# Assigning the high half of the W split to one engine, and the place of the score matmuls in the tensor engine's step

A Trainium2 kernel in raw Bass, reviewed for correctness before it was run.

## The reference

~~~python
import numpy as np
import jax
import jax.numpy as jnp
def _softmax(x, axis=-1):
    return jax.nn.softmax(x, axis=axis)
def _gelu(x):
    return jax.nn.gelu(x, approximate=True)
def _silu(x):
    return jax.nn.silu(x)
def _sigmoid(x):
    return jax.nn.sigmoid(x)
def _layernorm(x, axis=-1, eps=1e-05):
    m = jnp.mean(x, axis=axis, keepdims=True)
    v = jnp.var(x, axis=axis, keepdims=True)
    return (x - m) / jnp.sqrt(v + eps)
def _scatter_add(tgt, idx, src, axis=0):
    return tgt.at[idx].add(src)
def _segment_sum(src, seg, n):
    return jax.ops.segment_sum(src, seg, n)
kernel_name = 'mk_rec_standalone_d1_rec_r8_cd14e1'
def setup_inputs(seed: int=0):
    np.random.seed(seed)
    _w = jnp.asarray
    def _rec_inputs():
        import jax
        import jax.numpy as jnp
        _rk = jax.random.key(seed)
        r_F = -7.10856e-05 + 0.999911 * jax.random.normal(jax.random.fold_in(_rk, 1), (2048, 64, 128), jnp.float32)
        return r_F
    r_F = _rec_inputs()
    def _L0_rec_setup():
        import jax, jax.numpy as jnp
        import numpy as np
        B, NF, D = (1024, 64, 128)
        key = jax.random.key(seed)
        k1, k2, k3, k4 = jax.random.split(key, 4)
        F = jax.random.normal(k1, (B, NF, D), dtype=jnp.float32)
        W = jax.random.normal(k2, (NF, NF, D), dtype=jnp.float32) * 0.05
        K_w = jax.random.normal(k3, (D, D), dtype=jnp.float32) * (1.0 / np.sqrt(D))
        Q_w = jax.random.normal(k4, (D, D), dtype=jnp.float32) * (1.0 / np.sqrt(D))
        return {'F': F, 'W': W, 'K_w': K_w, 'Q_w': Q_w}
    _L0_rec_all = _L0_rec_setup()
    _L0_rec_in = {k: v for k, v in _L0_rec_all.items() if k in ('W', 'K_w', 'Q_w')}
    del _L0_rec_all
    return {'r_F': r_F, 'L0_rec_W': _L0_rec_in['W'], 'L0_rec_K_w': _L0_rec_in['K_w'], 'L0_rec_Q_w': _L0_rec_in['Q_w']}
def reference(r_F, L0_rec_W, L0_rec_K_w, L0_rec_Q_w):
    import jax
    import jax.numpy as jnp
    def _L0_rec_ref(F, W, K_w, Q_w):
        import jax, jax.numpy as jnp
        import numpy as np
        B, NF, D = (1024, 64, 128)
        Kf = jnp.einsum('bjd,ed->bje', F, K_w)
        S = jnp.einsum('bid,bjd->bij', F, Kf)
        out = jnp.einsum('bij,ijd->bid', S, W)
        out = out + jnp.einsum('bid,ed->bie', F, Q_w)
        return out
    y = _L0_rec_ref(r_F, L0_rec_W, L0_rec_K_w, L0_rec_Q_w)
    return y
_drawn_inputs = setup_inputs
def setup_inputs(seed=0):
    import zlib
    import numpy as np
    out = dict(_drawn_inputs(seed))
    spreads = {}
    factors = {}
    for name, (base, spread) in spreads.items():
        noise = np.random.default_rng([zlib.crc32(name.encode()), seed]).standard_normal(out[name].shape)
        drawn = base * np.exp(spread * noise) if base else spread * noise
        out[name] = jnp.asarray(drawn.astype(out[name].dtype))
    for name, factor in factors.items():
        out[name] = (out[name] * factor).astype(out[name].dtype)
    return out
~~~

## The kernel before

This version passed the check below.

~~~python
from contextlib import ExitStack
import concourse.bass as bass
from concourse import mybir
F32 = mybir.dt.float32
F32R = mybir.dt.float32r
ALU = mybir.AluOpType
COPY = mybir.ActivationFunctionType.Copy
P = 128
D = 128
N = 64
B = 2048
TILES = B // P
CB = 8
CHUNK = CB * N
STEPS = P // CB
IR = N // STEPS
FRONT = TILES * STEPS
PAIR = 2 * N
GROUP = 8
GROUPS = FRONT // GROUP
LAG = STEPS // GROUP
LOADS = 4
OBUF = 2
WPIECES = STEPS
WROWS = N // WPIECES
def build(nc, f_t, k_t, q_t, w, out):
    with ExitStack() as ctx:
        def sbuf(name, shape, dt=F32):
            return ctx.enter_context(nc.sbuf_tensor(name, shape, dt))
        def psum(name, shape):
            return ctx.enter_context(nc.psum_tensor(name, shape, F32))
        def sem(name):
            return ctx.enter_context(nc.semaphore(name))
        f_ring = sbuf("f_ring", [D, LOADS * 2, CHUNK])
        f_hi = sbuf("f_hi", [D, CHUNK], F32R)
        f_lo = sbuf("f_lo", [D, CHUNK], F32R)
        kf = sbuf("kf", [D, 2, CHUNK])
        s_t = sbuf("s_t", [P, N, 2 * P], F32R)
        f_q = sbuf("f_q", [D, N, 2 * P])
        w_hl = sbuf("w_hl", [P, N, 2 * D], F32R)
        k_raw = sbuf("k_raw", [D, D])
        k_hi = sbuf("k_hi", [D, D], F32R)
        k_lo = sbuf("k_lo", [D, D], F32R)
        q_sb = sbuf("q_sb", [D, D])
        o_sb = sbuf("o_sb", [P, OBUF, IR * D])
        w_raw = f_q[:, :, P:2 * P]
        kf_ps = psum("kf_ps", [D, 2, CHUNK])
        s_ps = psum("s_ps", [P, 2, CB // 2, PAIR])
        o_ps = psum("o_ps", [P, 2, IR, 2 * D])
        f_in = [sem(f"f_in{n}") for n in range(LOADS)]
        k_in, q_in = sem("k_in"), sem("q_in")
        w_in = [sem(f"w_in{n}") for n in range(WPIECES)]
        o_stored = [sem(f"o_stored{n}") for n in range(OBUF)]
        tail_stored = [sem(f"tail_stored{n}") for n in range(GROUP)]
        k_split = sem("k_split")
        fhi_done = sem("fhi_done")
        flo_done = sem("flo_done")
        kf_done = sem("kf_done")
        kf_copied = sem("kf_copied")
        s_done = sem("s_done")
        shi_done = sem("shi_done")
        slo_done = sem("slo_done")
        fq_done = sem("fq_done")
        whi_even = sem("whi_even")
        whi_odd = sem("whi_odd")
        wlo_done = sem("wlo_done")
        o_done = sem("o_done")
        ohi_done = sem("ohi_done")
        out_done = sem("out_done")
        def arrived(eng, g, r):
            turn = (g - r) // GROUP if isinstance(g, int) else (g - r) >> 3
            eng.wait_ge(f_in[r // 2], turn * 16 + 16)
        def o_buffer(h, r):
            if isinstance(h, int) and h >= FRONT - STEPS:
                return f_ring[:, r, :].rearrange("p (i d) -> p i d", i=IR), tail_stored[r]
            return o_sb[:, r % OBUF, :].rearrange("p (i d) -> p i d", i=IR), o_stored[r % OBUF]
        def pieces(g):
            return [n for n in ([0, 1] if g == 0 else [g + 1]) if n < WPIECES]
        def wait(eng, semaphore, count):
            if not (isinstance(count, int) and count <= 0):
                eng.wait_ge(semaphore, count)
        def groups(eng, step):
            def one(j):
                base = j * GROUP
                col = (j % 4) * (GROUP * CB) if isinstance(j, int) else (j & 3) * (GROUP * CB)
                static = isinstance(j, int)
                for r in range(GROUP):
                    step(j, base, r, col, not static or j < GROUPS, not static or j >= LAG)
            for j in range(LAG + 1):
                one(j)
            with nc.Fori(LAG + 1, GROUPS - 1, engines=[eng.engine], hint_back_edge=True) as j:
                one(j)
            for j in range(GROUPS - 1, GROUPS + LAG):
                one(j)
        block = ctx.enter_context(nc.Block())
        @block.sync
        def _(sp):
            w_jid = w.rearrange("i j d -> j i d")
            def load_f(m, slot):
                sp.dma_start(f_ring[:, 2 * slot:2 * slot + 2, :],
                             f_t[bass.ds(m, 1), :, :, :].rearrange("o d c n -> (o d) c n")
                             ).then_inc(f_in[slot], 16)
            def load_w(n):
                rows = slice(n * WROWS, (n + 1) * WROWS)
                for half in range(2):
                    sp.dma_start(w_raw[half * N:(half + 1) * N, rows, :], w_jid[:, rows, :]
                                 ).then_inc(w_in[n], 16)
            def store(tile, i0, r, h):
                sp.wait_ge(out_done, h + 3)
                dst = out[bass.ds(tile * P, P), bass.ds(i0, IR), :]
                rows, stored = o_buffer(h, r)
                sp.dma_start(dst, rows).then_inc(stored, 16)
            load_f(0, 0)
            sp.dma_start(k_raw[:, :], k_t).then_inc(k_in, 16)
            for m in range(1, LOADS - 1):
                load_f(m, m)
            load_w(0)
            load_w(1)
            load_w(2)
            sp.dma_start(q_sb[:, :], q_t).then_inc(q_in, 16)
            def step(j, base, r, col, front, back):
                static = isinstance(j, int)
                if r % 2 == 0 and not (static and base + r + 6 >= FRONT):
                    wait(sp, s_done, base + r)
                    wait(sp, fq_done, base + r)
                    load_f(j * 4 + (r + 6) // 2, (r // 2 + 3) % LOADS)
                if static and base + r + 3 < WPIECES:
                    load_w(base + r + 3)
                if static:
                    h = base + r - STEPS - 1
                    if h >= 0:
                        store(h // STEPS, (h % STEPS) * IR, h % GROUP, h)
                elif r == 0:
                    store((j - LAG - 1) >> 1, ((j - LAG - 1) & 1) * (GROUP * IR) + (GROUP - 1) * IR,
                          GROUP - 1, base - STEPS - 1)
                else:
                    store((j - LAG) >> 1, ((j - LAG) & 1) * (GROUP * IR) + (r - 1) * IR,
                          r - 1, base + (r - 1 - STEPS))
            groups(sp, step)
            store(TILES - 1, (STEPS - 1) * IR, GROUP - 1, FRONT - 1)
            for n in range(OBUF):
                sp.wait_ge(o_stored[n], 16 * ((FRONT - STEPS) // OBUF))
            for n in range(GROUP):
                sp.wait_ge(tail_stored[n], 16 * (STEPS // GROUP))
        @block.scalar
        def _(act):
            def split_f(g, r):
                arrived(act, g, r)
                wait(act, kf_done, g)
                nc.scalar.activation(f_hi[:, :], f_ring[:, r, :], COPY).then_inc(fhi_done, 1)
            def copy_kf(g, r):
                act.wait_ge(kf_done, g + 1)
                wait(act, s_done, g - 1)
                nc.scalar.activation(kf[:, r % 2, :], kf_ps[:, r % 2, :], COPY).then_inc(kf_copied, 1)
            def store_s_hi(g, r, col):
                act.wait_ge(s_done, g + 1)
                for half in range(2):
                    rows = slice(half * N, (half + 1) * N)
                    ins = nc.scalar.activation(
                        s_t[rows, :, bass.ds(col + (r * CB + 4 * half), 4)],
                        s_ps[rows, r % 2, :, rows].rearrange("p k i -> p i k"), COPY)
                ins.then_inc(shi_done, 1)
            def copy_out_hi(h, r):
                act.wait_ge(o_done, h + 1)
                rows, stored = o_buffer(h, r)
                if stored in o_stored:
                    wait(act, stored, (h - r % OBUF) * (16 // OBUF))
                elif h < FRONT - STEPS + GROUP:
                    act.wait_ge(s_done, FRONT)
                    act.wait_ge(fq_done, FRONT)
                else:
                    act.wait_ge(stored, 16)
                nc.scalar.activation(rows, o_ps[:, r % 2, :, 0:D], COPY).then_inc(ohi_done, 1)
            act.wait_ge(k_in, 16)
            nc.scalar.activation(k_hi[:, :], k_raw[:, :], COPY).then_inc(k_split, 1)
            split_f(0, 0)
            copy_kf(0, 0)
            split_f(1, 1)
            def step(j, base, r, col, front, back):
                static = isinstance(j, int)
                g = base + r
                if back and not (static and g == STEPS):
                    copy_out_hi(base + (r - STEPS - 1), (r - 1) % GROUP)
                if front and not (static and g + 2 >= FRONT):
                    split_f(base + (r + 2), (r + 2) % GROUP)
                if front and not (static and g + 1 >= FRONT):
                    copy_kf(base + (r + 1), (r + 1) % GROUP)
                if front:
                    if r == 0:
                        wait(act, o_done, base - STEPS)
                    store_s_hi(g, r, col)
                for n in pieces(g) if static else []:
                    if n % 2 == 1:
                        continue
                    rows = slice(n * WROWS, (n + 1) * WROWS)
                    act.wait_ge(w_in[n], 32)
                    nc.scalar.activation(w_hl[:, rows, 0:D], w_raw[:, rows, :], COPY).then_inc(whi_even, 1)
            groups(act, step)
            copy_out_hi(FRONT - 1, GROUP - 1)
        @block.vector
        def _(dve):
            def split_f(g, r):
                dve.wait_ge(fhi_done, g + 1)
                wait(dve, kf_done, g)
                nc.vector.tensor_tensor(f_lo[:, :], f_ring[:, r, :], f_hi[:, :].bitcast(F32),
                                        ALU.subtract).then_inc(flo_done, 1)
            def store_s_lo(g, r, col):
                dve.wait_ge(shi_done, g + 1)
                for half in range(2):
                    rows = slice(half * N, (half + 1) * N)
                    other = slice((1 - half) * N, (2 - half) * N)
                    cols = bass.ds(col + (r * CB + 4 * half), 4)
                    ins = nc.vector.tensor_tensor(
                        s_t[other, :, cols],
                        s_ps[rows, r % 2, :, rows].rearrange("p k i -> p i k"),
                        s_t[rows, :, cols].bitcast(F32), ALU.subtract)
                ins.then_inc(slo_done, 1)
            def sum_out(h, r):
                dve.wait_ge(ohi_done, h + 1)
                rows, _ = o_buffer(h, r)
                nc.vector.tensor_tensor(rows, o_ps[:, r % 2, :, D:2 * D], rows,
                                        ALU.add).then_inc(out_done, 1)
            dve.sem_inc(out_done, 2)
            dve.wait_ge(k_split, 1)
            nc.vector.tensor_tensor(k_lo[:, :], k_raw[:, :], k_hi[:, :].bitcast(F32),
                                    ALU.subtract).then_inc(k_split, 1)
            split_f(0, 0)
            split_f(1, 1)
            def step(j, base, r, col, front, back):
                static = isinstance(j, int)
                g = base + r
                if back and not (static and g == STEPS):
                    sum_out(base + (r - STEPS - 1), (r - 1) % GROUP)
                if front and not (static and g + 2 >= FRONT):
                    split_f(base + (r + 2), (r + 2) % GROUP)
                if front:
                    store_s_lo(g, r, col)
                for n in pieces(g) if static else []:
                    rows = slice(n * WROWS, (n + 1) * WROWS)
                    if n % 2 == 1:
                        dve.wait_ge(w_in[n], 32)
                        nc.vector.tensor_copy(w_hl[:, rows, 0:D], w_raw[:, rows, :]
                                              ).then_inc(whi_odd, 1)
                        dve.wait_ge(whi_odd, n // 2 + 1)
                    else:
                        dve.wait_ge(whi_even, n // 2 + 1)
                    nc.vector.tensor_tensor(w_hl[:, rows, D:2 * D], w_raw[:, rows, :],
                                            w_hl[:, rows, 0:D].bitcast(F32),
                                            ALU.subtract).then_inc(wlo_done, 1)
            groups(dve, step)
            sum_out(FRONT - 1, GROUP - 1)
        @block.gpsimd
        def _(pool):
            def copy_fq(g, r, col):
                arrived(pool, g, r)
                nc.gpsimd.tensor_copy(
                    f_q[:, :, bass.ds(col + r * CB, CB)].rearrange("d i (h k) -> d i h k", h=2),
                    f_ring[:, r, :].rearrange("d (k h i) -> d i h k", k=4, h=2)).then_inc(fq_done, 1)
            def step(j, base, r, col, front, back):
                static = isinstance(j, int)
                g = base + r
                if front:
                    if static and g == STEPS:
                        pool.wait_ge(wlo_done, WPIECES)
                    if r == 0:
                        wait(pool, o_done, base - STEPS)
                    copy_fq(g, r, col)
            groups(pool, step)
        @block.tensor
        def _(pe):
            def project(g, n):
                pe.wait_ge(flo_done, g + 1)
                wait(pe, kf_copied, g - 1)
                dst = kf_ps[:, n % 2, :]
                nc.tensor.matmul(dst, k_hi[:, :], f_hi[:, :], start=True, stop=False)
                nc.tensor.matmul(dst, k_hi[:, :], f_lo[:, :], start=False, stop=False)
                nc.tensor.matmul(dst, k_lo[:, :], f_hi[:, :], start=False, stop=True
                                 ).then_inc(kf_done, 1)
            def scores(g, n):
                pe.wait_ge(kf_copied, g + 1)
                wait(pe, slo_done, g - 1)
                for k in range(CB // 2):
                    cols = slice(k * PAIR, (k + 1) * PAIR)
                    ins = nc.tensor.matmul(s_ps[:, n % 2, k, :], kf[:, n % 2, cols],
                                           f_ring[:, n % GROUP, cols], start=True, stop=True)
                ins.then_inc(s_done, 1)
            def rows_out(tile_parity, n, half):
                for x in range(2 * half, 2 * half + 2):
                    i = n * IR + x
                    cols = slice(tile_parity * P, (tile_parity + 1) * P)
                    nc.tensor.matmul(o_ps[:, n % 2, x, :], s_t[:, i, cols], w_hl[:, i, :],
                                     start=True, stop=False, skip_group_check=True)
                    ins = nc.tensor.matmul(o_ps[:, n % 2, x, 0:D], f_q[:, i, cols], q_sb[:, :],
                                           start=False, stop=True, skip_group_check=True)
                if half == 1:
                    ins.then_inc(o_done, 1)
            def tile(base, parity, front=True, back=True, last=False):
                for n in range(STEPS):
                    g = base + n
                    if front and not (last and n == STEPS - 1):
                        project(base + (n + 1), n + 1)
                    if front and n == 0:
                        scores(g, n)
                    if back:
                        if n == 0:
                            pe.wait_ge(slo_done, base)
                            pe.wait_ge(fq_done, base)
                        pe.wait_ge(out_done, base + (n - STEPS + 1))
                        rows_out(1 - parity, n, 0)
                    if front and n > 0:
                        scores(g, n)
                    if back:
                        rows_out(1 - parity, n, 1)
            pe.wait_ge(k_split, 2)
            project(0, 0)
            tile(0, 0, back=False)
            pe.wait_ge(q_in, 16)
            pe.wait_ge(wlo_done, WPIECES)
            with nc.Fori(0, TILES // 2 - 1, engines=[pe.engine], hint_back_edge=True) as pair:
                base = pair * (2 * STEPS) + STEPS
                tile(base, 1)
                tile(base + STEPS, 0)
            tile(FRONT - STEPS, 1, last=True)
            tile(FRONT, 0, front=False)
def kernel(r_F, L0_rec_W, L0_rec_K_w, L0_rec_Q_w):
    import numpy as np
    import concourse.bacc as bacc
    from concourse.bass_utils import run_bass_kernel_spmd
    f = np.asarray(r_F).reshape(FRONT // 2, 2, 2, CB // 2, N, D)
    f_t = np.ascontiguousarray(f.transpose(0, 5, 1, 3, 2, 4)).reshape(FRONT // 2, D, 2, CHUNK)
    arrays = {
        "f_t": f_t,
        "k_t": np.ascontiguousarray(np.asarray(L0_rec_K_w).T),
        "q_t": np.ascontiguousarray(np.asarray(L0_rec_Q_w).T),
        "w": np.ascontiguousarray(np.asarray(L0_rec_W)),
    }
    nc = bacc.Bacc("TRN2", target_bir_lowering=False, num_devices=1, dynamic_dma_scratch_size=1024)
    args = [nc.dram_tensor(n, a.shape, F32, kind="ExternalInput").ap() for n, a in arrays.items()]
    out = nc.dram_tensor("out", (B, N, D), F32, kind="ExternalOutput").ap()
    build(nc, *args, out)
    r = run_bass_kernel_spmd(nc, [arrays], core_ids=[0])
    return r.results[0]["out"]
~~~

## The change

The rounded high part of every W piece is now made by ScalarE, counted by one semaphore `whi_done`, and VectorE makes only the low residue. In the steady loop the tensor engine issues each step's score matmuls straight after the projection, ahead of both halves of the output rows. ScalarE and VectorE can then start storing the scores of a step while the output rows of the earlier tile are still being computed. The arithmetic and the buffers stay as they were.

~~~diff
--- before.py
+++ after.py
@@ -60,10 +60,9 @@
         s_done = sem("s_done")
         shi_done = sem("shi_done")
         slo_done = sem("slo_done")
         fq_done = sem("fq_done")
-        whi_even = sem("whi_even")
-        whi_odd = sem("whi_odd")
+        whi_done = sem("whi_done")
         wlo_done = sem("wlo_done")
         o_done = sem("o_done")
         ohi_done = sem("ohi_done")
         out_done = sem("out_done")
@@ -189,13 +188,11 @@
                     if r == 0:
                         wait(act, o_done, base - STEPS)
                     store_s_hi(g, r, col)
                 for n in pieces(g) if static else []:
-                    if n % 2 == 1:
-                        continue
                     rows = slice(n * WROWS, (n + 1) * WROWS)
                     act.wait_ge(w_in[n], 32)
-                    nc.scalar.activation(w_hl[:, rows, 0:D], w_raw[:, rows, :], COPY).then_inc(whi_even, 1)
+                    nc.scalar.activation(w_hl[:, rows, 0:D], w_raw[:, rows, :], COPY).then_inc(whi_done, 1)
             groups(act, step)
             copy_out_hi(FRONT - 1, GROUP - 1)
         @block.vector
         def _(dve):
@@ -236,15 +233,9 @@
                 if front:
                     store_s_lo(g, r, col)
                 for n in pieces(g) if static else []:
                     rows = slice(n * WROWS, (n + 1) * WROWS)
-                    if n % 2 == 1:
-                        dve.wait_ge(w_in[n], 32)
-                        nc.vector.tensor_copy(w_hl[:, rows, 0:D], w_raw[:, rows, :]
-                                              ).then_inc(whi_odd, 1)
-                        dve.wait_ge(whi_odd, n // 2 + 1)
-                    else:
-                        dve.wait_ge(whi_even, n // 2 + 1)
+                    dve.wait_ge(whi_done, n + 1)
                     nc.vector.tensor_tensor(w_hl[:, rows, D:2 * D], w_raw[:, rows, :],
                                             w_hl[:, rows, 0:D].bitcast(F32),
                                             ALU.subtract).then_inc(wlo_done, 1)
             groups(dve, step)
@@ -298,17 +289,17 @@
                 for n in range(STEPS):
                     g = base + n
                     if front and not (last and n == STEPS - 1):
                         project(base + (n + 1), n + 1)
-                    if front and n == 0:
+                    if front:
                         scores(g, n)
                     if back:
                         if n == 0:
                             pe.wait_ge(slo_done, base)
                             pe.wait_ge(fq_done, base)
                         pe.wait_ge(out_done, base + (n - STEPS + 1))
                         rows_out(1 - parity, n, 0)
-                    if front and n > 0:
+                    if False:
                         scores(g, n)
                     if back:
                         rows_out(1 - parity, n, 1)
             pe.wait_ge(k_split, 2)
~~~

## The check

The check is the build for the chip, then a run in the instruction-level simulator with its race detector on. The run must end, and the outputs must be finite and agree with the reference within bounds. The ways it can end:

A. it passes
B. a data race: two accesses to the same memory (SBUF, PSUM or DRAM) that nothing orders, a PSUM bank conflict among them
C. a semaphore race: a wait that different increments can meet, or an increment or clear that is not ordered with a wait and can change what the wait sees
D. deadlock or hang: instructions wait on each other for ever, whether the build finds the cycle, the simulator stops, or the run times out
E. NaN or inf turns up in an output or on the way
F. wrong values: finite, but they differ from the reference by more than the check allows
G. a read of memory that was never written or still holds another tile's data, or an access out of bounds
H. the build refuses the kernel: no space, an operand or instruction that the hardware rules do not allow, or a check of the builder such as low-precision accumulation
I. the chip stops the program with an error

## The review, before the run

**Order on the tensor engine (deadlock).** This is the place that deserves the least trust. For n > 0, `scores(g, n)` used to sit between the two `rows_out` halves; it now precedes the `out_done` wait and both halves. Let PE step g hold project(g+1), scores(g) and the rows of h = g-16.
- scores(g) needs `kf_copied` >= g+1, which is `copy_kf(g)` in ACT step g-1. Ahead of it there, `copy_out_hi(g-18)` needs `o_done` >= g-17, and PE step g-2 leaves exactly that. `split_f(g+1)` needs `kf_done` >= g+1, given by project(g) in PE step g-1.
- scores(g) also needs `slo_done` >= g-1. DVE step g-2 gives this after scores(g-2) and `sum_out(g-19)`, whose `o_done` >= g-18 comes from PE step g-3.
- ACT's `wait(act, o_done, base - STEPS)`, when it falls in step g-2, asks for g-18. PE step g-3 has reached it.
- The rows need `out_done` >= g-15. Two come from `sem_inc`, the rest through `sum_out(g-18)` in DVE step g-1, which rests on PE step g-2.
- The `o_sb` wait behind `copy_out_hi(g-18)` needs store g-20 in SP step g-3, which asks for `s_done` and `fq_done` no higher than g-3.

No edge points from PE step g's front work to its own or later rows, so no cycle appears.

At n = 0 the order is unchanged. Tile 0 has `back=False`, so nothing lay between the two places. The last front tile skips only the projection at n = 15. The closing tile has `front=False`. `if False:` is dead Python, so scores are issued once per g and `s_done` still reaches 256.

**What `s_done` used to imply.** It now fires before half 0 of the same step's rows, so anyone using it as proof of those rows would break.
- SP's `load_f` overwrites only `f_ring`, which `rows_out` does not read. Its wait for g covers scores(g-2) and scores(g-1), the last score reads of that slot.
- ACT's tail reuse of `f_ring` waits for `s_done` and `fq_done` at 256. The split reads precede through `flo_done`, project and `kf_copied`.
- `kf` reuse waits for `s_done` >= g-1, which is scores(g-2).
- `s_t` and `f_q` reuse is held by `o_done`, and `o_ps` by `out_done`. Neither leans on `s_done`.

**PSUM.** `kf_ps` takes 2 banks, `s_ps` 2 and `o_ps` 4, which is all eight. scores(g) writes bank g%2 only after `store_s_lo(g-2)`, which itself waits for ACT's read. Scores are closed single matmuls in a bank of their own. Each `o_ps` half has its own bank, and each x finishes before the next start clears the written bits. Moving the scores breaks no accumulation.

**W split.** `pieces(g)` gives 0 and 1 at g = 0, then g+1 up to 15 at g = 14. All of these lie in the static groups j = 0..2. ACT emits them in rising n, so `whi_done` counts n+1 after piece n and `dve.wait_ge(whi_done, n + 1)` names that very piece. The semaphore has one incrementing engine.

ACT's `act.wait_ge(w_in[n], 32)` covers both half DMAs. DVE inherits that through `whi_done`, as even pieces already did. Piece g+1 is loaded by SP step g-2 or in the prologue, so ACT's extra wait is met. DVE's dropped `whi_odd` wait protected only its own copy, which is gone.

**Reuse of `w_raw`.** Pool writes that half of `f_q` from g = 16, after `wlo_done` >= 16, and each increment follows both the ACT and the DVE read. PE reads `w_hl` after the same count. All 64 rows of high and low are written.

**Build and numerics.** No name `whi_even` or `whi_odd` remains, and there is one semaphore fewer. The ACT copy into F32R is the form even pieces used, and the low part is taken from the value actually stored. Shapes and operands are unchanged.

Chances: A 95%, B 1.5%, C 0.5%, D 1.5%, E 0.2%, F 0.6%, G 0.2%, H 0.4%, I 0.1%.

Forecast: A.

## The result

The version passed the check.

## Why

The version passed, so the task is to say which lines carry it. The lines below are a reading of the code. The run gives only one overall verdict.

**Moving the scores.** In PE step g the order is now `project`, `scores(g, n)`, the `out_done` wait, and both halves of `rows_out` for h = g-16. The rows raise one semaphore, and only at the end: `if half == 1: ins.then_inc(o_done, 1)`. In the earlier version, for n > 0, the scores already stood before that half.

The work and waits that precede `o_done` on this engine are therefore the same as before, and whoever waits on `o_done` gains no new dependency. The signal `s_done` loses predecessors: the `out_done` wait and half 0 no longer stand before it. The third signal of this engine, `kf_done`, is raised by `project` ahead of both places and keeps its predecessors. With no dependency added through any of the three, this move cannot close a new cycle. At n = 0 nothing moved.

**What was lost.** `s_done` no longer shows that half 0 of the same step is finished, so every reuse that needs the rows must have its own guard.
- `o_ps` is held by `pe.wait_ge(out_done, base + (n - STEPS + 1))`. It asks for g-15. With the two from `dve.sem_inc(out_done, 2)`, that is `sum_out(g-18)`, the last reader of the bank pair about to be written. A count one lower would let PE write while VectorE still reads.
- `s_t` and `f_q` are held by the `wait(..., o_done, base - STEPS)` lines on ScalarE and GpSimd. VectorE inherits ScalarE's through `shi_done`. GpSimd has no `s_done` wait, so without its own line `copy_fq` could overwrite columns that `rows_out` still reads.
- The stores of the current step and the rows beside them use different halves of the `s_t` columns: `rows_out(1 - parity, ...)` reads the other tile's half.
- `load_f` overwrites `f_ring`, which `rows_out` does not read.

**PSUM.** `kf_ps`, `s_ps` and `o_ps` take 2 + 2 + 4 banks, which is all eight. The Trainium skill's "PSUM — Partial Sum Buffer" states that a starting matmul clears the written bits of its whole bank on the quadrants it writes. Scores go to `s_ps`, so their starts cannot disturb an open sum in `o_ps`, whether they come before or between the halves. Within one `o_ps` bank, each x completes both matmuls before the next x starts.

**The W split.** `pieces(g)` gives 0 and 1 at g = 0, then g+1 up to 15 at g = 14, always rising. ScalarE is the only incrementer of `whi_done`, so `dve.wait_ge(whi_done, n + 1)` means exactly that piece n is written. Keeping the old form `n // 2 + 1` would have been the small slip. For n = 1 it asks for 1, which piece 0 already gives, so VectorE could read the high half of piece 1 before it exists.

ScalarE now also waits for odd loads. For g ≥ 2 the load of piece g+1 is issued in SP step g-2 by `load_w(base + r + 3)`; pieces 0 to 2 are loaded in the prologue. SP's waits in that step ask for no more than g-2, so the loads do not depend on the step that waits for them.

GpSimd's reuse of `w_raw` from g = 16 follows `pool.wait_ge(wlo_done, WPIECES)`. Each `wlo_done` increment follows VectorE's read, and that follows ScalarE's read through `whi_done`.

**Not settled.** No run shows either change alone (not run), or whether the kernel became faster. The bounds and the size of the error are not shown.

## On a chip

The simulator pass leaves open how the real engine timings interleave around these semaphores. The Trainium skill's "VectorE: DVE Perf Modes" names a known trn2 bug in which high-rate semaphore increments from one engine can deadlock another; in each step of its steady loop this kernel increments semaphores from all four compute engines, and nothing shown says whether its rate is high enough. That the chip rounds a ScalarE copy into F32R as the simulator does also rests on nothing shown; the low part is at least taken from the stored value, by `w_hl[:, rows, 0:D].bitcast(F32)`.

## The review in hindsight

The forecast was right. The deciding step was to treat the moved matmuls as a change in what the semaphores prove: the section on what `s_done` used to imply visits the reuses of buffers that wait on that signal and finds that the reuse of `o_ps`, `s_t` and `f_q` is held by other semaphores. The count `n + 1` against rising pieces from a single incrementer settles VectorE's wait in the W split.

The deadlock section reaches the correct end by a long walk over step offsets. A shorter argument was available in the code. `o_done` is raised only at `half == 1`, which already followed the scores, so its predecessors did not change, `kf_done` is raised ahead of both places, and `s_done` only lost some. That closes the question of a new cycle from the move without tracing each engine. The walk itself holds: `out_done` >= g-15 does come from `sum_out(g-18)`, and `slo_done` >= g-1 does come from DVE step g-2.

## What to carry to other kernels

When instructions move inside one engine's stream, list for each semaphore that engine raises which work and waits now precede the increment. Predecessors gained can close a cycle; predecessors lost can leave a buffer unguarded, so look up every waiter on that semaphore. When two producers with their own counters become one, recompute each wait from the order in which the new producer emits, and follow the last read of any buffer that is reused to the wait that guards the reuse.
